# A change to a kernel

A Trainium2 kernel in Tile for eight cores. Each change is traced through the code before it is run; then its result is given, and at the end why.

## The inputs

From the reference program:

~~~python
kernel_name = 'mk_cond_seq_d2_seqx_r4_787b85'
~~~

The reference program's inputs, by name, type and shape, before any split over the cores:

~~~text
x: bfloat16 [2, 1024, 288]
cond_1152: bfloat16 [2, 288]
L0_cond_W_qkv: bfloat16 [288, 864]
L0_cond_b_qkv: bfloat16 [864]
L0_cond_W_proj: bfloat16 [288, 288]
L0_cond_b_proj: bfloat16 [288]
L0_cond_W_fc1: bfloat16 [288, 1152]
L0_cond_b_fc1: bfloat16 [1152]
L0_cond_W_fc2: bfloat16 [1152, 288]
L0_cond_b_fc2: bfloat16 [288]
L0_cond_W_ada: bfloat16 [288, 1728]
L0_cond_b_ada: bfloat16 [1728]
L1_cond_w_adaln: bfloat16 [288, 1728]
L1_cond_b_adaln: bfloat16 [1728]
L1_cond_w_qkv: bfloat16 [288, 864]
L1_cond_b_qkv: bfloat16 [864]
L1_cond_w_proj: bfloat16 [288, 288]
L1_cond_b_proj: bfloat16 [288]
L1_cond_w_gate: bfloat16 [288, 4]
L1_cond_w1: bfloat16 [4, 288, 1152]
L1_cond_b1: bfloat16 [4, 1152]
L1_cond_w2: bfloat16 [4, 1152, 288]
L1_cond_b2: bfloat16 [4, 288]
~~~

## The kernel

This version passes the check below.

~~~python
import concourse.bass as bass
import concourse.tile as tile
from concourse import mybir
from concourse.libnrt import PhysicalAddress, logical_to_physical_core_id
from concourse.masks import make_identity
F32 = mybir.dt.float32
F16 = mybir.dt.float16
BF16 = mybir.dt.bfloat16
ACTF = mybir.ActivationFunctionType
OP = mybir.AluOpType
AX = mybir.AxisListType
PSUM = bass.MemoryType.PSUM
SHIFT = 30.0
QS = 18 ** -0.5
KV_V = 512
KV_W = 512 + 304
GELU = ACTF.Gelu_apprx_tanh
LOOK = 2
def input_shard_spec():
    return {"x": ("core_a", ("core_b", "hbm"), None), "cond_1152": ("core_a", None)}
def chip_peers(arm):
    node = arm.node_id_4
    base = arm.logical % 128 - arm.logical % 8
    addr = [PhysicalAddress.from_phys(logical_to_physical_core_id(base + r, node, trn_type="TRN2"))
            for r in range(8)]
    return arm.logical % 8, addr
def kk(k):
    return 97 if k == 2 else 96
def kernel(tc, ins, outs):
    nc = tc.nc
    with tc.tile_pool(name="w", bufs=1) as W, tc.tile_pool(name="act", bufs=1) as A, \
            tc.tile_pool(name="tmp", bufs=3) as T, \
            tc.tile_pool(name="ps_s", bufs=2, space=PSUM) as PS, \
            tc.tile_pool(name="ps_o", bufs=1, space=PSUM) as PO, \
            tc.tile_pool(name="ps_m", bufs=2, space=PSUM) as PM:
        with tc.manual_schedule(engines={mybir.EngineType.PE, mybir.EngineType.Activation, mybir.EngineType.DVE,
                                        mybir.EngineType.Pool}):
            Kernel(tc, nc, ins, outs[0], W, A, T, PS, PO, PM).run()
class Kernel:
    def __init__(self, tc, nc, ins, out, W, A, T, PS, PO, PM):
        self.tc, self.nc, self.ins, self.out = tc, nc, ins, out
        self.W, self.A, self.T, self.PS, self.PO, self.PM = W, A, T, PS, PO, PM
        self.gate_dep = None
        self.last_gelu = None
    def mps(self, dt=F32, n=512):
        return self.PM.tile([128, n], dt, name="ps_m", tag="m")
    def order(self, later, earlier, sync=False):
        self.tc.add_manual_dep(
            later.ins, earlier.ins.name,
            mybir.DependencyInfo(mybir.DependencyClass.Sync if sync else mybir.DependencyClass.NoSync,
                                 mybir.DependencyReason.DATA), reason="order")
    def dma(self, eng, out, in_):
        d = eng.dma_start(out=out, in_=in_)
        if self.gate_dep is not None:
            self.order(d, self.gate_dep, sync=True)
        return d
    def load_aug(self, eng, name, w, b, n, tag=None):
        t = self.W.tile([97, 3, n], BF16, name=name, tag=tag or name)
        self.dma(eng, t[0:96, :, :], w.rearrange("(k p) n -> p k n", p=96))
        self.dma(eng, t[96:97, 2, :], b)
        return t
    def load_qkv(self, l, w, b, engs):
        self.dma(engs[0], self.qkv_w[l][0:96], w.rearrange("(k p) n -> p k n", p=96))
        self.dma(engs[1], self.qkv_w[l][96:97, 2, 576:864], b[None, 576:864])
        with self.nc.allow_non_contiguous_dma(reason="16 short runs per bias row"):
            for i in range(2):
                self.dma(engs[1], self.wqk[l][96:97, 2, i, :, :].rearrange("p q (h d) -> p (q h) d", d=32)[:, :, 0:18],
                         b[None, 288 * i:288 * (i + 1)].rearrange("o (h d) -> o h d", d=18))
    def clear_qk(self, l, eng):
        w = self.wqk[l]
        eng.memset(w[:], 0.0)
        for i, v in enumerate((-SHIFT / QS, 1.0)):
            eng.memset(w[96:97, 2, i, :, :].rearrange("p q (h d) -> p (q h) d", d=32)[:, :, 18:19], v)
    def pad_qk(self, l, engs):
        w, src = self.wqk[l], self.qkv_w[l]
        for n, (i, q) in enumerate((i, q) for i in range(2) for q in range(4)):
            engs[n % len(engs)].tensor_copy(
                w[0:96, :, i, q, :].rearrange("p k (h d) -> p k h d", d=32)[:, :, :, 0:18],
                src[0:96, :, i * 288 + q * 72:i * 288 + (q + 1) * 72].rearrange("p k (h d) -> p k h d", d=18))
    def act_set_exp(self):
        p = self.nc.scalar.preload_act_table_set("exp_and_others")
        if self.last_gelu is not None:
            self.order(p, self.last_gelu)
    def ln_stats(self, src):
        nc, T = self.nc, self.T
        st = T.tile([128, 6], F32, name="st", tag="st")
        mv = T.tile([128, 2], F32, name="mv", tag="mv")
        rs = T.tile([128, 1], F32, name="rs", tag="rs")
        nc.vector.bn_stats(st[:], src)
        nc.vector.bn_aggr(mv[:], st[:])
        nc.vector.tensor_scalar(rs[:], mv[:, 1:2], 1e-6, None, OP.add)
        nc.gpsimd.tensor_tensor(rs[:], rs[:], self.mhalf[:], OP.pow)
        return mv, rs
    def ln_apply(self, src, xh, mr):
        self.nc.vector.tensor_scalar(xh, src, mr[0][:, 0:1], mr[1][:], OP.subtract, OP.mult)
    def transposes(self, xh):
        ps = self.PM.tile([96, 3, 128], F16, name="ps_t", tag="m")
        for c in range(3):
            self.nc.tensor.transpose(ps[:, c, :], xh[:, c * 96:(c + 1) * 96], self.ident[:])
        return ps
    def modulate(self, ps, hT, ss, o, act_help):
        nc = self.nc
        for c in range(3):
            if act_help:
                nc.scalar.activation(hT[0:96, c, :], ps[:, c, :], ACTF.Identity,
                                     bias=ss[:, o + c:o + c + 1], scale=ss[:, o + 3 + c:o + 4 + c])
            else:
                nc.vector.tensor_scalar(hT[0:96, c, :], ps[:, c, :],
                                        ss[:, o + 3 + c:o + 4 + c], ss[:, o + c:o + c + 1], OP.mult, OP.add)
    def warm(self, n):
        ps = self.mps()
        for _ in range(n):
            self.nc.tensor.matmul(ps[:], lhsT=self.zero[:, 0:128], rhs=self.zero[:], start=True, stop=True)
    def new_hT(self, name):
        t = self.A.tile([97, 3, 128], F16, name=name)
        self.nc.vector.memset(t[96:97, 2, :], 1.0)
        return t
    def ada_cols(self, l, o):
        nc = self.nc
        w = self.ada_w[l]
        ss = self.ss[l]
        ps = self.mps()
        for jj in range(2):
            j = jj + o // 2
            for c in range(3):
                for k in range(3):
                    nc.tensor.matmul(ps[0:96, jj * 3 + c:jj * 3 + c + 1],
                                     lhsT=w[0:kk(k), k, j * 288 + c * 96:j * 288 + c * 96 + 96],
                                     rhs=self.sc[0:kk(k), k:k + 1], start=(k == 0), stop=(k == 2))
        nc.vector.tensor_copy(ss[:, o:o + 3], ps[0:96, 0:3])
        nc.vector.tensor_scalar(ss[:, o + 3:o + 6], ps[0:96, 3:6], 1.0, None, OP.add)
    def ada_gate(self, l, j):
        nc = self.nc
        ps = self.mps()
        for k in range(3):
            nc.tensor.matmul(ps[:, 0:288], lhsT=self.scb[0:kk(k), k, :],
                             rhs=self.ada_w[l][0:kk(k), k, j * 288:(j + 1) * 288], start=(k == 0), stop=(k == 2))
        gt = self.W.tile([128, 288], F32, name="g%d_%d" % (l, j), tag="g%d%d" % (l, j))
        nc.vector.tensor_copy(gt[:], ps[:, 0:288])
        return gt
    def k_proj(self, l, t, hT, eng=None):
        nc = self.nc
        ps = self.mps()
        for q in range(4):
            for k in range(3):
                nc.tensor.matmul(ps[:, q * 128:(q + 1) * 128], lhsT=self.wqk[l][0:kk(k), k, 1, q, :],
                                 rhs=hT[0:kk(k), k, :], start=(k == 0 and q == 0), stop=(k == 2),
                                 skip_group_check=True)
        if eng is nc.scalar:
            nc.scalar.copy(self.kv[l][t][0][:, 0:512], ps[:])
        else:
            nc.vector.tensor_copy(self.kv[l][t][0][:, 0:512], ps[:])
    def v_proj(self, l, t, hT):
        nc = self.nc
        ps = self.mps()
        for k in range(3):
            nc.tensor.matmul(ps[:, 0:288], lhsT=hT[0:kk(k), k, :], rhs=self.qkv_w[l][0:kk(k), k, 576:864],
                             start=(k == 0), stop=(k == 2))
        nc.vector.tensor_copy(self.kv[l][t][0][:, KV_V:].rearrange("p (h d) -> p h d", d=19)[:, :, 0:18],
                              ps[:, 0:288].rearrange("p (h d) -> p h d", d=18))
    def q_proj(self, l, t, hT, act_help):
        nc = self.nc
        for p in range(2):
            ps = self.mps()
            for i in range(2):
                for k in range(3):
                    nc.tensor.matmul(ps[:, i * 128:(i + 1) * 128], lhsT=self.wqk[l][0:kk(k), k, 0, 2 * p + i, :],
                                     rhs=hT[0:kk(k), k, :], start=(k == 0 and i == 0), stop=(k == 2),
                                     skip_group_check=True)
            for j in range(4):
                r = slice(32 * j, 32 * j + 32)
                dst, src = self.qm[t][r, j, 2 * p:2 * p + 2, :], ps[r, 0:256].rearrange("p (q n) -> p q n", n=128)
                if p == 1 and act_help:
                    nc.scalar.copy(dst, src)
                else:
                    nc.vector.tensor_copy(dst, src)
    def exchange(self, l, ts):
        tc = self.tc
        recv = [self.kv[l][t][j] for j in range(1, 4) for t in ts]
        with tc.collective(replica_groups=[list(range(8))], shared_outs=[t[:] for t in recv], sems=4) as cc:
            passed = cc.remote_sem_update_broadcast(cc.sems[3]).ins
            for arm in tc.SwitchCoreId([mybir.EngineType.Pool], n=512):
                r, addr = chip_peers(arm)
                for j in range(1, 4):
                    pa = addr[r - r % 4 + (r - j) % 4]
                    for t in ts:
                        cc.remote_dma(self.kv[l][t][j][:], self.kv[l][t][0][:], remote_sem=cc.sems[j - 1],
                                      pid=pa.pnc, routing_id=pa.rid, dma_engine_mask=0xffff)
            for j in range(1, 4):
                cc.wait_inc(cc.sems[j - 1], 16 * len(ts), acquire=[self.kv[l][t][j][:] for t in ts])
            cc.wait_inc(cc.sems[3], passed.remote_sem_inc(), acquire=[self.kv[l][ts[-1]][3][:]])
    def S(self, u):
        nc = self.nc
        l, qt, halves = self.units[u]
        sp = self.PS.tile([128, 2, 512], F32, name="s_ps", tag="s")
        for i, (q, (j, kt)) in enumerate(halves):
            nc.tensor.matmul(sp[:, i, :], lhsT=self.kv[l][kt][j][:, q * 128:(q + 1) * 128],
                             rhs=self.qm[qt][:, :, q, :], start=True, stop=True)
        pt = self.T.tile([128, 2, 512], BF16, name="pt", tag="pt", bufs=3)
        nc.scalar.activation(pt[:], sp[:], ACTF.Exp, scale=QS)
        self.pts[u] = pt
    def PV(self, u):
        nc = self.nc
        l, qt, halves = self.units[u]
        pt = self.pts.pop(u)
        n = self.seen.get((l, qt), 0)
        if n == 0:
            self.o_ps[l, qt] = self.PO.tile([128, 512], F32, name="o_ps%d" % qt, tag="o%d" % qt)
        o = self.o_ps[l, qt]
        last = None
        for i, (q, (j, kt)) in enumerate(halves):
            for jh in range(4):
                h = 4 * q + jh
                last = nc.tensor.matmul(
                    o[:, h * 19:(h + 1) * 19], lhsT=pt[:, i, jh * 128:(jh + 1) * 128],
                    rhs=self.kv[l][kt][j][:, KV_V + h * 19:KV_V + (h + 1) * 19],
                    start=(n == 0 and jh == 0 and i == 0), stop=(n == 15), skip_group_check=True)
        self.seen[l, qt] = n + 1
        return last
    def attn_out(self, l, t, xres, xo, wp):
        nc = self.nc
        ov = self.o_ps[l, t][:, 0:304].rearrange("p (h d) -> p h d", d=19)
        rec = self.T.tile([128, 16], F32, name="rec", tag="rec")
        osb = self.T.tile([128, 288], F16, name="osb", tag="osb", bufs=2)
        nc.vector.reciprocal(rec[:], ov[:, :, 18])
        nc.vector.tensor_tensor(osb[:].rearrange("p (h d) -> p h d", d=18), ov[:, :, 0:18],
                                rec[:, :, None].to_broadcast([128, 16, 18]), OP.mult)
        yield 1
        oT = self.oT[l][t]
        ps = self.PM.tile([72, 4, 128], F16, name="ps_t", tag="m")
        for c in range(4):
            nc.tensor.transpose(ps[:, c, :], osb[:, c * 72:(c + 1) * 72], self.ident[:])
        nc.vector.tensor_copy(oT[0:72, :, :], ps[:])
        yield 1
        ps = self.mps()
        for c in range(4):
            n = 73 if c == 3 else 72
            nc.tensor.matmul(ps[:, 0:288], lhsT=oT[0:n, c, :], rhs=wp()[0:n, c, :], start=(c == 0), stop=(c == 3))
        nc.vector.tensor_tensor(xo[:], ps[:, 0:288], xres, OP.add)
    def norm_T(self, src, hT, ss, o, fast, gap=3):
        xh = self.T.tile([128, 288], F16, name="xh", tag="xh")
        mr = self.ln_stats(src)
        self.ln_apply(src, xh[:], mr)
        yield 1 if fast else gap
        self.modulate(self.transposes(xh[:]), hT, ss, o, False)
        yield 1
    def fc1_group(self, ps, w1, chunks, hT):
        nc = self.nc
        for i, c in enumerate(chunks):
            for k in range(3):
                nc.tensor.matmul(ps[:, i * 128:(i + 1) * 128], lhsT=w1[0:kk(k), k, c * 128:(c + 1) * 128],
                                 rhs=hT[0:kk(k), k, :], start=(k == 0 and i % 4 == 0), stop=(k == 2),
                                 skip_group_check=True)
    def fc2(self, w2, b2, hm, ps):
        nc = self.nc
        nc.tensor.matmul(ps[:, 0:288], lhsT=self.ones[:], rhs=b2[:], start=True, stop=False)
        for c in range(9):
            nc.tensor.matmul(ps[:, 0:288], lhsT=hm[:, c, :], rhs=w2[:, c, :], start=False, stop=(c == 8))
    def chain0(self, t):
        nc, A, T = self.nc, self.A, self.T
        x2 = A.tile([128, 288], F32, name="x2_%d" % t)
        yield from self.attn_out(0, t, self.xt[:, t, :], x2, lambda: self.G["wp0"])
        h2T = self.new_hT("h2T0_%d" % t)
        yield from self.norm_T(x2[:], h2T, self.ss[0], 6, t == 1)
        hm = T.tile([128, 36, 128], F16, name="hmall", tag="hmall", bufs=2)[:, 0:9, :]
        if t == 0:
            for g in range(3):
                ps = self.mps()
                self.fc1_group(ps, self.fc1, range(3 * g, 3 * g + 3), h2T)
                nc.vector.tensor_copy(hm[:, 3 * g:3 * g + 3, :], ps[:, 0:384].rearrange("p (c n) -> p c n", n=128))
                yield 1
            self.last_gelu = nc.scalar.activation(hm[:], hm[:], GELU)
        else:
            for g in range(3):
                ps = self.mps()
                self.fc1_group(ps, self.fc1, range(3 * g, 3 * g + 3), h2T)
                self.last_gelu = nc.scalar.activation(hm[:, 3 * g:3 * g + 3, :],
                                                      ps[:, 0:384].rearrange("p (c n) -> p c n", n=128), GELU)
        self.act_set_exp()
        yield 1
        ps = self.mps()
        self.fc2(self.w2g, self.b2g, hm, ps)
        x3 = A.tile([128, 288], F32, name="x3_%d" % t)
        nc.vector.tensor_tensor(x3[:], ps[:, 0:288], x2[:], OP.add)
        self.x3[t] = x3
        hT = self.new_hT("hT1_%d" % t)
        yield from self.norm_T(x3[:], hT, self.ss[1], 0, True)
        self.k_proj(1, t, hT, nc.scalar if t == 1 else nc.vector)
        yield 1
        self.v_proj(1, t, hT)
        self.exchange(1, [t])
        yield 1
        self.q_proj(1, t, hT, True)
        yield 1
    def gating(self, hT):
        nc, T = self.nc, self.T
        lg = T.tile([128, 4], F32, name="lg", tag="lg")
        ps = self.mps()
        for k in range(3):
            nc.tensor.matmul(ps[:, 0:4], lhsT=hT[0:96, k, :], rhs=self.L1["gate"][:, k, :],
                             start=(k == 0), stop=(k == 2))
        nc.vector.tensor_copy(lg[:], ps[:, 0:4])
        cnt = T.tile([128, 4], F32, name="cnt", tag="cnt")
        cmp = T.tile([128, 4, 4], F32, name="cmp", tag="cmp")
        for j in range(4):
            lj = lg[:, j:j + 1]
            if j > 0:
                nc.vector.tensor_tensor(cmp[:, j, 0:j], lj.to_broadcast([128, j]), lg[:, 0:j], OP.is_gt)
            nc.vector.tensor_tensor(cmp[:, j, j:4], lj.to_broadcast([128, 4 - j]), lg[:, j:4], OP.is_ge)
        nc.vector.tensor_reduce(cnt[:], cmp[:].rearrange("p j e -> p e j"), AX.X, OP.add)
        sel = T.tile([128, 4], F32, name="sel", tag="sel")
        nc.vector.tensor_scalar(sel[:], cnt[:], 2.5, None, OP.is_lt)
        sl = T.tile([128, 4], F32, name="sl", tag="sl")
        nc.vector.tensor_tensor(sl[:], sel[:], lg[:], OP.mult)
        sm = T.tile([128, 1], F32, name="sm", tag="sm")
        nc.vector.tensor_reduce(sm[:], sl[:], AX.X, OP.add)
        d = T.tile([128, 4], F32, name="d", tag="d")
        nc.vector.tensor_scalar(d[:], lg[:], 2.0, sm[:], OP.mult, OP.subtract)
        nc.scalar.activation(d[:], d[:], ACTF.Tanh, scale=0.5)
        nc.vector.tensor_scalar(d[:], d[:], 0.5, 0.5, OP.mult, OP.add)
        cw = T.tile([128, 4], F32, name="cw", tag="cw")
        nc.vector.tensor_tensor(cw[:], d[:], sel[:], OP.mult)
        return cw
    def chain1(self, t, tail):
        nc, A, T, L1 = self.nc, self.A, self.T, self.L1
        x4 = A.tile([128, 288], F32, name="x4_%d" % t)
        yield from self.attn_out(1, t, self.x3[t][:], x4, lambda: self.G["wp1"])
        h2T = self.new_hT("h2T1_%d" % t)
        yield from self.norm_T(x4[:], h2T, self.ss[1], 6, tail)
        hm = T.tile([128, 36, 128], F16, name="hmall", tag="hmall", bufs=2)
        acc = A.tile([128, 288], F32, name="acc%d" % t)
        def out_expert(e):
            ps = self.mps()
            self.fc2(L1["w2"][e], L1["b2"][e], hm[:, 9 * e:9 * e + 9, :], ps)
            if e == 0:
                nc.vector.tensor_scalar(acc[:], ps[:, 0:288], cw[:, 0:1], None, OP.mult)
            else:
                nc.vector.scalar_tensor_tensor(acc[:], ps[:, 0:288], cw[:, e:e + 1], acc[:], OP.mult, OP.add)
        def group(ps, c0, c1):
            for i, c in enumerate(range(c0, c1)):
                for k in range(3):
                    nc.tensor.matmul(ps[:, i * 128:(i + 1) * 128],
                                     lhsT=L1["w1"][c // 9][0:kk(k), k, (c % 9) * 128:(c % 9 + 1) * 128],
                                     rhs=h2T[0:kk(k), k, :], start=(k == 0 and i % 4 == 0), stop=(k == 2),
                                     skip_group_check=True)
        def gelu(c0, c1, src):
            self.last_gelu = nc.scalar.activation(hm[:, c0:c1, :], src, GELU)
        cw = self.gating(h2T)
        yield 1
        c = 0
        while c < 36 and not self.attn_done:
            ps = self.mps()
            group(ps, c, c + 4)
            nc.vector.tensor_copy(hm[:, c:c + 4, :], ps[:].rearrange("p (c n) -> p c n", n=128))
            c += 4
            yield 2
        done = 0
        if c:
            gelu(0, c, hm[:, 0:c, :])
        while done < 4:
            if c < 36:
                n = min(8, 36 - c)
                ps = self.PS.tile([128, 1024], F32, name="s_ps", tag="s")
                group(ps, c, c + n)
                gelu(c, c + n, ps[:, 0:128 * n].rearrange("p (c n) -> p c n", n=128))
                c += n
                yield 1
            if 9 * (done + 1) <= c - 8 or c == 36:
                out_expert(done)
                done += 1
                yield 1
        fin = A.tile([128, 288], BF16, name="fin%d" % t)
        nc.vector.tensor_tensor(acc[:], acc[:], self.G["g1"][:], OP.mult)
        nc.vector.tensor_tensor(fin[:], acc[:], x4[:], OP.add)
        fall = A.tile([128, 8, 288], BF16, name="fall%d" % t)
        with self.tc.collective(replica_groups=[list(range(8))], shared_outs=[fall[:]], sems=1) as cc:
            inc = cc.remote_dma_broadcast_einops(fall[:], fin[:], remote_sem=cc.sems[0], repeat="R p f -> S p R f")
            cc.wait_inc(cc.sems[0], inc, acquire=[fall[:]])
        of = self.out.rearrange("b (r t p) c -> p (b r) t c", t=2, p=128)
        nc.sync.dma_start(out=of[:, :, t, :], in_=fall[:])
        yield 1
    def b2_rows(self, name):
        t = self.W.tile([128, 288], BF16, name=name)
        self.nc.gpsimd.memset(t[:], 0.0)
        return t
    def run(self):
        tc, nc, ins, W, A, T = self.tc, self.nc, self.ins, self.W, self.A, self.T
        p0, p1 = "L0_cond_", "L1_cond_"
        c_col = W.tile([96, 3], BF16, name="c_col")
        xt = self.xt = A.tile([128, 2, 288], BF16, name="xt")
        ada0 = W.tile([97, 3, 1728], BF16, name="ada0", tag="ada")
        self.ada_w = [ada0]
        self.qkv_w = [W.tile([97, 3, 864], BF16, name="qkv%d" % l) for l in range(2)]
        self.wqk = [W.tile([97, 3, 2, 4, 128], BF16, name="wqk%d" % l) for l in range(2)]
        self.ss = [W.tile([96, 12], F32, name="ss%d" % l) for l in range(2)]
        self.zero = W.tile([128, 512], F16, name="zero")
        self.mhalf = W.tile([128, 1], F32, name="mhalf")
        self.sc = W.tile([97, 3], F16, name="sc")
        self.qm = [A.tile([128, 4, 4, 128], F16, name="qm%d" % t) for t in range(2)]
        self.ident = W.tile([128, 128], F16, name="ident")
        wa = ins[p0 + "W_ada"].rearrange("(k p) n -> p k n", p=96)
        nc.sync.dma_start(out=xt[:], in_=ins["x"][0].rearrange("(t p) c -> p t c", p=128))
        with nc.allow_non_contiguous_dma(reason="tiny"):
            nc.scalar.dma_start(out=c_col[:], in_=ins["cond_1152"][0].rearrange("(k p) -> p k", p=96))
        nc.sync.dma_start(out=ada0[0:96, :, 0:576], in_=wa[:, :, 0:576])
        nc.scalar.dma_start(out=ada0[96:97, 2, :], in_=ins[p0 + "b_ada"][None, :])
        self.act_set_exp()
        nc.vector.memset(self.zero[:], 0.0)
        nc.vector.memset(self.mhalf[:], -0.5)
        nc.vector.memset(self.sc[:], 1.0)
        make_identity(nc, self.ident[:])
        hT = [self.new_hT("hT0_%d" % t) for t in range(2)]
        self.clear_qk(0, nc.vector)
        self.load_qkv(0, ins[p0 + "W_qkv"], ins[p0 + "b_qkv"], [nc.sync, nc.sync])
        nc.sync.dma_start(out=ada0[0:96, :, 576:1728], in_=wa[:, :, 576:1728])
        self.warm(9)
        nc.gpsimd.memset(self.qm[0][:], 0.0)
        xh = [T.tile([128, 288], F16, name="xh", tag="xh") for t in range(2)]
        ex = W.tile([96, 3], F32, name="ex")
        nc.scalar.activation(ex[:], c_col[:], ACTF.Exp, scale=-1.0)
        mr0 = self.ln_stats(xt[:, 0, :])
        nc.vector.tensor_scalar(ex[:], ex[:], 1.0, None, OP.add)
        nc.vector.reciprocal(ex[:], ex[:])
        nc.vector.tensor_tensor(self.sc[0:96, :], ex[:], c_col[:], OP.mult)
        mr1 = self.ln_stats(xt[:, 1, :])
        self.ln_apply(xt[:, 0, :], xh[0][:], mr0)
        self.ln_apply(xt[:, 1, :], xh[1][:], mr1)
        nc.gpsimd.memset(self.qm[1][:], 0.0)
        self.pad_qk(0, [nc.vector])
        self.ada_cols(0, 0)
        pt0 = [self.transposes(xh[t][:]) for t in range(2)]
        for t in range(2):
            self.modulate(pt0[t], hT[t], self.ss[0], 0, t == 1)
        self.scb = W.tile([97, 3, 128], F16, name="scb")
        nc.gpsimd.tensor_copy(self.scb[:], self.sc[:, :, None].to_broadcast([97, 3, 128]))
        self.kv = [[[A.tile([128, KV_W], F16, name="kv%d_%d_%d" % (l, t, j)) for j in range(4)]
                    for t in range(2)] for l in range(2)]
        for l in range(2):
            for t in range(2):
                nc.gpsimd.memset(self.kv[l][t][0][:, KV_V:], 1.0)
        self.oT = [[A.tile([73, 4, 128], F16, name="oT%d_%d" % (l, t)) for t in range(2)] for l in range(2)]
        self.ones = W.tile([128, 128], F16, name="ones")
        def load_proj(eng, l, w, b):
            t = W.tile([73, 4, 288], BF16, name="proj%d" % l)
            nc.gpsimd.memset(t[:], 0.0)
            self.dma(eng, t[0:72], w.rearrange("(k p) n -> p k n", p=72))
            self.dma(eng, t[72:73, 3, :], b)
            return t
        proj = [load_proj(nc.sync, 0, ins[p0 + "W_proj"], ins[p0 + "b_proj"][None, :])]
        self.fc1 = self.load_aug(nc.sync, "fc1", ins[p0 + "W_fc1"], ins[p0 + "b_fc1"][None, :], 1152)
        fc2 = W.tile([128, 9, 288], BF16, name="fc2")
        self.dma(nc.sync, fc2[:], ins[p0 + "W_fc2"].rearrange("(k p) n -> p k n", p=128))
        b2_0 = self.b2_rows("b2_0")
        self.dma(nc.sync, b2_0[0:1, :], ins[p0 + "b_fc2"][None, :])
        L1 = self.L1 = {}
        G = self.G = {}
        self.x3 = [None, None]
        self.w2g = W.tile([128, 9, 288], F16, name="w2g")
        self.b2g = W.tile([128, 288], F16, name="b2g")
        def fold_gate(l, g):
            wp = W.tile([73, 4, 288], F16, name="wp%d" % l)
            for c in range(4):
                nc.gpsimd.tensor_tensor(wp[:, c, :], proj[l][:, c, :], g[0:73, :], OP.mult)
            return wp
        def hook_load(last):
            self.gate_dep = last
            w = W.tile([97, 3, 1728], BF16, name="ada1", tag="ada")
            self.dma(nc.sync, w[0:96], ins[p1 + "w_adaln"].rearrange("(k p) n -> p k n", p=96))
            self.dma(nc.sync, w[96:97, 2, :], ins[p1 + "b_adaln"][None, :])
            self.ada_w.append(w)
            self.clear_qk(1, nc.gpsimd)
            self.load_qkv(1, ins[p1 + "w_qkv"], ins[p1 + "b_qkv"], [nc.sync, nc.sync])
            proj.append(load_proj(nc.sync, 1, ins[p1 + "w_proj"], ins[p1 + "b_proj"][None, :]))
            L1["gate"] = W.tile([96, 3, 4], BF16, name="wgate")
            self.dma(nc.sync, L1["gate"][:], ins[p1 + "w_gate"].rearrange("(k p) n -> p k n", p=96))
            L1["w1"], L1["w2"], L1["b2"] = [], [], []
            for e in range(4):
                L1["w1"].append(self.load_aug(nc.sync, "w1_%d" % e, ins[p1 + "w1"][e], ins[p1 + "b1"][e:e + 1], 1152))
                t = W.tile([128, 9, 288], BF16, name="w2_%d" % e)
                self.dma(nc.sync, t[:], ins[p1 + "w2"][e].rearrange("(k p) n -> p k n", p=128))
                L1["w2"].append(t)
                b2 = self.b2_rows("b2_1_%d" % e)
                self.dma(nc.sync, b2[0:1, :], ins[p1 + "b2"][e:e + 1])
                L1["b2"].append(b2)
        def gate_msa0(last):
            G["wp0"] = fold_gate(0, self.ada_gate(0, 2))
        def gate_mlp0(last):
            g = self.ada_gate(0, 5)
            nc.gpsimd.tensor_tensor(self.b2g[:], b2_0[:], g[:], OP.mult)
            for c in range(9):
                nc.gpsimd.tensor_tensor(self.w2g[:, c, :], fc2[:, c, :], g[:], OP.mult)
        def pad1(last):
            self.pad_qk(1, [nc.gpsimd])
        def gate_msa1(last):
            G["wp1"] = fold_gate(1, self.ada_gate(1, 2))
        def gate_mlp1(last):
            G["g1"] = self.ada_gate(1, 5)
        U = self.units = []
        quads = range(4)
        def both(l, qt, k0, k1):
            return [(l, qt, [(q, k0), (q, k1)]) for q in quads]
        def single(l, qt, k):
            return [(l, qt, [(q, k), (q + 1, k)]) for q in (0, 2)]
        U += both(0, 0, (0, 0), (0, 1)) + both(0, 1, (0, 0), (0, 1))
        for qt in range(2):
            for j in range(1, 4):
                U += both(0, qt, (j, 0), (j, 1))
        U += single(1, 0, (0, 0)) + single(1, 0, (1, 0)) + both(1, 0, (2, 0), (3, 0))
        U += single(1, 1, (0, 0)) + single(1, 1, (1, 0))
        U += single(1, 0, (0, 1)) + single(1, 0, (1, 1)) + both(1, 0, (2, 1), (3, 1))
        U += both(1, 1, (2, 0), (3, 0)) + both(1, 1, (0, 1), (1, 1)) + both(1, 1, (2, 1), (3, 1))
        self.pts, self.seen, self.o_ps = {}, {}, {}
        self.attn_done = False
        N = len(U)
        hooks = {1: lambda last: self.ada_cols(0, 6), 2: gate_msa0, 3: gate_mlp0, 4: hook_load, 14: pad1,
                 15: lambda last: self.ada_cols(1, 0), 17: lambda last: self.ada_cols(1, 6), 33: gate_msa1,
                 41: gate_mlp1}
        c00, c01 = self.chain0(0), self.chain0(1)
        c10, c11 = self.chain1(0, False), self.chain1(1, True)
        plan = [[c00, 19, 1], [c01, 31, 2], [c10, 51, 1]]
        need = {32: (c00, c01), 40: (c01, None)}
        self.k_proj(0, 0, hT[0])
        self.q_proj(0, 0, hT[0], True)
        self.k_proj(0, 1, hT[1], nc.scalar)
        self.S(0)
        self.S(1)
        self.v_proj(0, 0, hT[0])
        self.v_proj(0, 1, hT[1])
        self.exchange(0, [0, 1])
        self.q_proj(0, 1, hT[1], False)
        for l in range(2):
            for t in range(2):
                nc.gpsimd.memset(self.oT[l][t][:], 1.0)
        nc.gpsimd.memset(self.ones[:], 1.0)
        ahead = 2
        for u in range(N):
            while ahead < min(N, u + 3) and ahead not in need:
                self.S(ahead)
                ahead += 1
            last = self.PV(u)
            if u in hooks:
                hooks[u](last)
            for st in plan:
                if u >= st[1]:
                    for _ in range(st[2]):
                        st[1] = u
                        d = next(st[0], None)
                        if d is None:
                            st[1] = N
                            break
                        if d > 1:
                            st[1] = u + d
                            break
            if u + 1 in need:
                first, second = need.pop(u + 1)
                while next(first, None) is not None:
                    more = next(first, None)
                    if second is not None:
                        next(second, None)
                    if more is None:
                        break
                while ahead < min(N, u + 3) and ahead not in need:
                    self.S(ahead)
                    ahead += 1
        self.attn_done = True
        rest = [c11, c10]
        while rest:
            d = next(rest[0], None)
            if d is None:
                rest.pop(0)
            elif len(rest) > 1:
                for _ in range(d):
                    if next(rest[1], None) is None:
                        rest.pop(1)
                        break
~~~

## The check

Each version is built for the chip and then run in the instruction-level simulator with its race detector on. The run must end, and the outputs must be finite and agree with the reference within bounds. A version can fail by a data race, a semaphore race, a deadlock, NaN or inf, wrong values, a read of memory that it has not written, or a refusal by the build. The simulator fills memory that was never written with NaN and refuses most reads of bytes that still belong to an earlier tile. Tile gives a tile its slot at its first write; tiles of one tag take their slots in the order in which the code first writes them, while other ready work may be reordered; a deadlock over slots is found when the kernel is built. The race detector takes semaphore waits and drains, with what follows from them, as order. Queue order serves between TensorE's matmuls and transposes, except in the row-tile case below; on another engine it does not order a compute instruction's write after an earlier compute instruction's read, whatever the distance. It also counts as data races, when nothing orders them, two engines on one PSUM bank and 32-partition quadrant, reads included; two matmuls from different row tiles of one tiling mode into one bank and quadrant; and two Pool instructions in which different Q7 cores both read or both write the same 16 partitions, the cores being counted from each operand's start partition. A wait on an engine's compute instruction covers its earlier compute instructions. Most reads of SBUF or PSUM bytes last written under another tensor's name are refused, padding included.

## Change 1, to the kernel above

~~~diff
--- before.py
+++ after.py
@@ -11,6 +11,7 @@
 AX = mybir.AxisListType
 PSUM = bass.MemoryType.PSUM
 SHIFT = 30.0
+DEN_MIN, DEN_MAX = 1e29, 1e30
 QS = 18 ** -0.5
 KV_V = 512
 KV_W = 512 + 304
@@ -217,28 +218,87 @@
                     start=(n == 0 and jh == 0 and i == 0), stop=(n == 15), skip_group_check=True)
         self.seen[l, qt] = n + 1
         return last
+    def range_check(self, l, t):
+        nc, T = self.nc, self.T
+        den = self.o_ps[l, t][:, 0:304].rearrange("p (h d) -> p h d", d=19)[:, :, 18]
+        low = T.tile([128, 16], F32, name="low", tag="low", bufs=2)
+        good = T.tile([128, 16], F32, name="good", tag="good", bufs=2)
+        cnt = T.tile([128, 1], F16, name="cntg", tag="cntg", bufs=2)
+        nc.vector.tensor_scalar(low[:], den, DEN_MIN, None, OP.is_ge)
+        nc.vector.scalar_tensor_tensor(good[:], den, DEN_MAX, low[:], OP.is_le, OP.mult)
+        with nc.allow_low_precision(reason="a count of at most 16 is exact in fp16"):
+            nc.vector.tensor_reduce(cnt[:], good[:], AX.X, OP.add)
+        return cnt
+    def range_flag(self, cnt):
+        nc = self.nc
+        ps = self.mps()
+        nc.tensor.matmul(ps[:, 0:1], lhsT=self.ones[:], rhs=cnt[:], start=True, stop=True)
+        flag = self.T.tile([1, 1], mybir.dt.int32, name="flag", tag="flag", bufs=2)
+        nc.vector.tensor_scalar(flag[:], ps[0:1, 0:1], 2047.5, None, OP.is_lt)
+        E = mybir.EngineType
+        return nc.values_load(flag[:], engines=[E.PE, E.Activation, E.DVE], min_val=0, max_val=1)
+    def true_max_attention(self, l, t):
+        nc, T = self.nc, self.T
+        o = self.o_ps[l, t]
+        first = True
+        sp = self.PS.tile([128, 8, 128], F32, name="s_ps", tag="s")
+        pT = self.PM.tile([128, 1024], BF16, name="ps_t", tag="m")
+        buf = T.tile([128, 36 * 128], BF16, name="hmall", tag="hmall", bufs=2)
+        mx = T.tile([128, 1], F32, name="mx", tag="mx", bufs=1)
+        pf, pf2 = buf[:, 0:1024], buf[:, 1024:2048]
+        for h in range(16):
+            q, jh = h // 4, h % 4
+            for i in range(8):
+                nc.tensor.matmul(sp[:, i, :], lhsT=self.qm[t][:, jh, q, :],
+                                 rhs=self.kv[l][i % 2][i // 2][:, q * 128:(q + 1) * 128],
+                                 start=(i % 4 == 0), stop=True, skip_group_check=True)
+            nc.vector.tensor_reduce(mx[:], sp[:], AX.XY, OP.max)
+            nc.vector.tensor_scalar(mx[:], mx[:], -QS, None, OP.mult)
+            nc.scalar.activation(pf, sp[:].rearrange("p i n -> p (i n)"), ACTF.Exp,
+                                 bias=mx[:], scale=QS)
+            for i in range(8):
+                nc.tensor.transpose(pT[:, i * 128:(i + 1) * 128], pf[:, i * 128:(i + 1) * 128], self.ident_b[:])
+            nc.vector.tensor_copy(pf2, pT[:])
+            for i in range(8):
+                nc.tensor.matmul(o[:, h * 19:(h + 1) * 19], lhsT=pf2[:, i * 128:(i + 1) * 128],
+                                 rhs=self.kv[l][i % 2][i // 2][:, KV_V + h * 19:KV_V + (h + 1) * 19],
+                                 start=first, stop=(i == 7), skip_group_check=True)
+                first = False
     def attn_out(self, l, t, xres, xo, wp):
         nc = self.nc
-        ov = self.o_ps[l, t][:, 0:304].rearrange("p (h d) -> p h d", d=19)
+        osb = self.T.tile([128, 288], F16, name="osb", tag="osb", bufs=2)
         rec = self.T.tile([128, 16], F32, name="rec", tag="rec")
-        osb = self.T.tile([128, 288], F16, name="osb", tag="osb", bufs=2)
-        nc.vector.reciprocal(rec[:], ov[:, :, 18])
-        nc.vector.tensor_tensor(osb[:].rearrange("p (h d) -> p h d", d=18), ov[:, :, 0:18],
-                                rec[:, :, None].to_broadcast([128, 16, 18]), OP.mult)
-        yield 1
         oT = self.oT[l][t]
-        ps = self.PM.tile([72, 4, 128], F16, name="ps_t", tag="m")
-        for c in range(4):
-            nc.tensor.transpose(ps[:, c, :], osb[:, c * 72:(c + 1) * 72], self.ident[:])
-        nc.vector.tensor_copy(oT[0:72, :, :], ps[:])
-        yield 1
-        ps = self.mps()
-        for c in range(4):
-            n = 73 if c == 3 else 72
-            nc.tensor.matmul(ps[:, 0:288], lhsT=oT[0:n, c, :], rhs=wp()[0:n, c, :], start=(c == 0), stop=(c == 3))
-        nc.vector.tensor_tensor(xo[:], ps[:, 0:288], xres, OP.add)
+        def normalize():
+            ov = self.o_ps[l, t][:, 0:304].rearrange("p (h d) -> p h d", d=19)
+            nc.vector.reciprocal(rec[:], ov[:, :, 18])
+            nc.vector.tensor_tensor(osb[:].rearrange("p (h d) -> p h d", d=18), ov[:, :, 0:18],
+                                    rec[:, :, None].to_broadcast([128, 16, 18]), OP.mult)
+        def o_transpose():
+            ps = self.PM.tile([72, 4, 128], F16, name="ps_t", tag="m")
+            for c in range(4):
+                nc.tensor.transpose(ps[:, c, :], osb[:, c * 72:(c + 1) * 72], self.ident[:])
+            nc.vector.tensor_copy(oT[0:72, :, :], ps[:])
+        def project():
+            ps = self.mps()
+            for c in range(4):
+                n = 73 if c == 3 else 72
+                nc.tensor.matmul(ps[:, 0:288], lhsT=oT[0:n, c, :], rhs=wp()[0:n, c, :], start=(c == 0), stop=(c == 3))
+            nc.vector.tensor_tensor(xo[:], ps[:, 0:288], xres, OP.add)
+        normalize()
+        cnt = self.range_check(l, t)
+        yield 1
+        o_transpose()
+        flag = self.range_flag(cnt)
+        yield 1
+        project()
+        with self.tc.If(flag > 0):
+            self.true_max_attention(l, t)
+            normalize()
+            o_transpose()
+            project()
     def norm_T(self, src, hT, ss, o, fast, gap=3):
-        xh = self.T.tile([128, 288], F16, name="xh", tag="xh")
+        xh = self.T.tile([128, 288], F16, name="xh", tag="xh", bufs=2)
         mr = self.ln_stats(src)
         self.ln_apply(src, xh[:], mr)
         yield 1 if fast else gap
@@ -411,11 +471,12 @@
         make_identity(nc, self.ident[:])
         hT = [self.new_hT("hT0_%d" % t) for t in range(2)]
         self.clear_qk(0, nc.vector)
+        self.ident_b = W.tile([128, 128], BF16, name="ident_b")
         self.load_qkv(0, ins[p0 + "W_qkv"], ins[p0 + "b_qkv"], [nc.sync, nc.sync])
         nc.sync.dma_start(out=ada0[0:96, :, 576:1728], in_=wa[:, :, 576:1728])
         self.warm(9)
         nc.gpsimd.memset(self.qm[0][:], 0.0)
-        xh = [T.tile([128, 288], F16, name="xh", tag="xh") for t in range(2)]
+        xh = [T.tile([128, 288], F16, name="xh", tag="xh", bufs=2) for t in range(2)]
         ex = W.tile([96, 3], F32, name="ex")
         nc.scalar.activation(ex[:], c_col[:], ACTF.Exp, scale=-1.0)
         mr0 = self.ln_stats(xt[:, 0, :])
@@ -532,6 +593,7 @@
             for t in range(2):
                 nc.gpsimd.memset(self.oT[l][t][:], 1.0)
         nc.gpsimd.memset(self.ones[:], 1.0)
+        nc.gpsimd.tensor_copy(self.ident_b[:], self.ident[:])
         ahead = 2
         for u in range(N):
             while ahead < min(N, u + 3) and ahead not in need:
~~~

### Trace

**Step 1. The hunks.**
- Constants: `DEN_MIN, DEN_MAX = 1e29, 1e30`.
- `range_check`: DVE reads column 18 of every head in `o_ps`; new tags `low`, `good`, `cntg`, two slots each.
- `range_flag`: one matmul into an `m` bank, an int32 `flag`, and a register load on PE, Activation and DVE.
- `true_max_attention`: one `s` slot (two banks), one `m` slot, one `hmall` slot, `mx`; it rewrites `o_ps[l, t]`.
- `attn_out`: three inner functions, run once before and once inside `tc.If(flag > 0)`.
- `xh` drops from three slots to two at both call sites.
- `ident_b`: allocated early, filled by Pool after `ones`.

**Step 2. Which way does the branch go?** Row 18 of the q weights has bias `-SHIFT / QS`, and that of the k weights has 1.0. Each score carries -30 after `scale=QS`. A denominator is a sum of 1024 terms exp(s-30), about 1e-10 for moderate scores. `den >= 1e29` is therefore false, `good` is 0, the count is 0, and the matmul gives 0 where 128*16 = 2048 would mean all good. `0 < 2047.5` gives flag 1. With these inputs the fallback always runs, so its result decides the outputs.

**Step 3. Is the fallback's arithmetic right?** For head h=0: q=0, jh=0. `lhsT=self.qm[t][:, 0, 0, :]` is [128, 128 queries], non-zero only in rows 0 to 31. `rhs` is the K block of quad 0, so the other heads meet zeros. Eight blocks fill `sp[:, i, :]` with queries on partitions and keys along the free axis. The start flags at i=0 and i=4 open the two banks; i=1..3 and 5..7 find clear bits and overwrite.

`mx` is the row maximum times -QS, and the exponential computes exp(QS*s - QS*max). The constant -30 cancels. Block i is key tile `kv[l][i % 2][i // 2]` for K and for V alike, so transposed block i meets its own V rows. A middle head, h=7, gives q=1, jh=3; the last, h=15, gives q=3, jh=3, with output columns 285 to 303. These match the layout of `PV`. Column 18 of V is 1.0 from the memset, so the denominator is at least about 1.

**Step 4. Does rewriting `o` keep partial sums apart?** Only h=0, i=0 has `start=first`. By the Trainium skill's PSUM page, that clears the bank's bits over all four quadrants and overwrites its own 19 columns. At h=0, i=1 the bits are set and the product adds. At h=1, i=0 columns 19 to 37 are still clear, so it overwrites, then adds. No second clear occurs. Old sums vanish entirely.

**Step 5. Are `o`, `qm` and `kv` still the right data?** `attn_out(0, 0)` starts at u=19, when units 8 to 19 have finished query tile 0. `qm[0]` is rewritten only by `q_proj(1, 0)`, later in the same generator. The next `o0` tile is first written at u=32, and `need[32]` exhausts `c00` first. For tile 1, c01 starts at u=31, `o1` is next needed at u=40, and `need[40]` exhausts c01. In layer 1, query tile 0 ends at u=51 and c10 starts there; tile 1 ends at u=63 and c11 follows the loop. All received kv blocks have already been read by `S`, so their arrival has been waited for.

**Step 6. Slots and banks.** PSUM is 2*2 (`s`) + 2 (`o`) + 2 (`m`) = 8 banks, unchanged. `sp` is 8*128*4 = 4096 bytes, the old slot size; `pT` is 1024*2 = 2048, one bank. Every earlier `m` tile is consumed in the step that wrote it, and pending `s` tiles have their exponentials already issued, so neither allocation waits on later code.

`hmall`: `buf` is 36*128 bf16, 9216 bytes, equal to the fp16 tile. The order is buf(0,0), hm(0,0), buf(0,1), hm(0,1), buf(1,0), hm(1,0), buf(1,1), hm(1,1). The worst overlap is hm(1,0) alive while c11 runs; buf(1,1) takes the other slot and hm(1,1) follows after its last read. Two slots suffice.

`xh` with two: the run's pair is dead after `pt0`. Later, c00 and c01 hold one each at most, and c10 and c11 likewise. No cycle.

**Step 7. Does SBUF still fit?** Bytes per partition, padded to 32. Before, W: 32 + 10368 + 10368 + 12288 + 128 + 1024 + 64 + 256 + 32 + 768 + 256 + 4608 + 6912 + 5184 + 576 + 5184 + 576 + 4608 + 4608 + 32 + 27648 + 20736 + 2304 = 118560. A: 1152 + 8192 + 6144 + 26112 + 4096 + 9216 + 1152 + 9216 = 65280. T: 288 + 1728 + 6144 + 192 + 1152 + 18432 + 576 + 192 + 96 = 28800. Sum 212640.

Added: `ident_b` 256, `low` 128, `good` 128, `cntg` 64, `flag` 64, `mx` 32, making 672; `xh` gives back 576. The new sum is 212736 against 208 KiB = 212992. It fits by 256 bytes, if nothing unseen takes more; the skill's SBUF page gives 208 KiB only as approximate.

**Step 8. Operand rules.** `scalar_tensor_tensor` takes `den` from PSUM and `low` from SBUF, one PSUM input. The fp16 count has its `allow_low_precision`. The matmul of `pf2` (bf16) by kv (fp16) pairs the types `PV` pairs. The transposes have bf16 in, identity and out, 128-element even runs on aligned words, which the PSUM page's transpose warning requires. `AX.XY` reduces both free axes of `sp` to one column. The activation reads 1024 fp32 across two banks with an SBUF fp32 bias. All pass.

**Step 9. Unwritten or unordered accesses?** `ident_b` is written by Pool before the main loop and first read near u=21. `ones` is likewise filled. `pf` and `pf2` are written whole before each read; the rest of `buf` is never read. `wp0` exists from hook 2, `wp1` from hook 33.

Within a head, PE writes `sp`, DVE and ACT read it, and head h+1 overwrites it: each is a tracked access on a named tile, and ACT's read follows DVE's through `mx`. `pT` has the same shape. `rec`, `osb`, `oT` and `xo` are rewritten under their own names, so the earlier readers are tracked.

**Step 10. Does the branch itself hold?** The instructions inside run on PE, Activation and DVE only, exactly the engines given to `values_load`. No Pool instruction, DMA or collective lies inside. The yields number two, as before, so the plan keeps its pacing. How the builder joins semaphores and slots around `tc.If` under `manual_schedule` is not printed. `order` links a gelu to a preload traced directly after it, outside the branch.

**Step 11. Weighing.** No fault was found. The thresholds force the fallback, yet that path computes the same softmax. The riskiest new access is the rewrite of `o_ps[l, t]` inside the branch; `start=first` on a single matmul, with `need` exhausting the chains before the next tile, closes it. Residual doubt lies in the 256-byte SBUF margin and the unseen branch machinery. The forecast is a pass.

Verdict before the run: it passes the check (chance of passing: 77 in 100).

### Result

The version passed the check.

## Why change 1 passed

A near version deadlocked:

~~~text
concourse.bass_interp.DeadlockException: Deadlock detected!
Tile pt_3938 (needed by I-3925, BassTileConditionalBlock from kernel.py::297) is waiting for a slot of tag 'pt' (without tag= or offset=, a tile's tag is its name) of pool 'tmp' (bufs=3); only 2 of that tag's slots are held (by pt_3874, pt_3909), but this control-flow block can't start until as many are free as its body uses.
If the tiles on a line above must be live at the same time, raise bufs= for their tag or give some of them another tag.
Core 0, ins I-4469, InstMemset from kernel.py::117 deadlocked waiting for instruction I-3925, BassTileConditionalBlock from kernel.py::297 to start in instruction I-4469
[cut]
~~~

From that version to this one:

~~~diff
--- before.py
+++ after.py
@@ -242,23 +242,21 @@
         o = self.o_ps[l, t]
         first = True
+        sp = self.PS.tile([128, 8, 128], F32, name="s_ps", tag="s")
+        pT = self.PM.tile([128, 1024], BF16, name="ps_t", tag="m")
+        buf = T.tile([128, 36 * 128], BF16, name="hmall", tag="hmall", bufs=2)
+        mx = T.tile([128, 1], F32, name="mx", tag="mx", bufs=1)
+        pf, pf2 = buf[:, 0:1024], buf[:, 1024:2048]
         for h in range(16):
             q, jh = h // 4, h % 4
-            sp = self.PS.tile([128, 8, 128], F32, name="s_ps", tag="s")
             for i in range(8):
                 nc.tensor.matmul(sp[:, i, :], lhsT=self.qm[t][:, jh, q, :],
                                  rhs=self.kv[l][i % 2][i // 2][:, q * 128:(q + 1) * 128],
                                  start=(i % 4 == 0), stop=True, skip_group_check=True)
-            mx = T.tile([128, 1], F32, name="mx", tag="mx", bufs=2)
             nc.vector.tensor_reduce(mx[:], sp[:], AX.XY, OP.max)
             nc.vector.tensor_scalar(mx[:], mx[:], -QS, None, OP.mult)
-            p = T.tile([128, 2, 512], BF16, name="pt", tag="pt", bufs=3)
-            nc.scalar.activation(p[:].rearrange("p a n -> p (a n)"), sp[:].rearrange("p i n -> p (i n)"), ACTF.Exp,
+            nc.scalar.activation(pf, sp[:].rearrange("p i n -> p (i n)"), ACTF.Exp,
                                  bias=mx[:], scale=QS)
-            pT = self.PM.tile([128, 1024], BF16, name="ps_t", tag="m")
-            pf = p[:].rearrange("p a n -> p (a n)")
             for i in range(8):
                 nc.tensor.transpose(pT[:, i * 128:(i + 1) * 128], pf[:, i * 128:(i + 1) * 128], self.ident_b[:])
-            ptt = T.tile([128, 2, 512], BF16, name="pt", tag="pt", bufs=3)
-            pf2 = ptt[:].rearrange("p a n -> p (a n)")
             nc.vector.tensor_copy(pf2, pT[:])
             for i in range(8):
~~~

The riskiest place is slot supply for the `tc.If` block. The message gives the rule: the block cannot start until as many slots of a tag are free as its body uses.

In the near version each head took two tiles of tag `pt`: `p`, which the transposes read, and `ptt`, which is first written after them. The loop `while ahead < min(N, u + 3) and ahead not in need` keeps exponentials ahead. For `c00`, started at u=19, the third step reaches the block at u=21, with units 22 and 23 already through `S` and their `PV` still to come. Those likely are `pt_3874` and `pt_3909`: two of three slots held, one free, while the body, which by the message cannot start with that one, needs at least two. Their releases come from `PV` traced after the block, and `manual_schedule` keeps PE in that order, so neither side moves; the blocked InstMemset is a later instruction waiting for the block.

Here the body takes no `pt`. `buf = T.tile([128, 36 * 128], BF16, name="hmall", tag="hmall", bufs=2)` holds both `pf` and `pf2`, and at most one other `hmall` tile is live at any of the four blocks. `sp` needs one `s` slot; pending `s` tiles are freed by exponentials traced earlier.

The values hold too: the flag is 1 for ordinary scores, and the fallback is a full softmax with the row maximum subtracted.

The trace in hindsight. The forecast was right. Step 6 decided most: its list of `hmall` tiles recounts correctly, and one free slot is enough for each block. It tested slots as if each tile were allocated singly, however. It never stated that the block reserves its body's slots up front, nor that two `pt` tiles are held at u=21, which is what makes moving off `pt` matter. Step 11 ranked the `o_ps` rewrite above this.

Step 7 recounts to 118560 + 65280 + 28800 = 212640, then 212736, against about 208 KiB; the pass settles that fit for the build. Step 10 left the join around `tc.If` to unseen builder code, and the pass settles that doubt for this schedule on the path taken, with the flag at 1. Behaviour on a chip is not run.

To carry over. When a conditional block is added between software-pipelined stages in Tile under `manual_schedule`, count for each tag its body allocates the slots held by tiles whose last reader is traced after the block, and check that the remaining slots cover the slots, at most the tag's `bufs`, that the whole body uses.
